# A change to a kernel

A Trainium2 kernel in Tile for eight cores. Each change is traced through the code before it is run; then its result is given, and at the end why.

## The inputs

From the reference program:

~~~python
kernel_name = 'mk_adj_preln_d1_adj_256_335a5b'
_drawn_inputs = setup_float32
def setup_float32(seed: int = 0):
    np.random.seed(seed)
    _w = jnp.asarray
    def _rec_inputs():
        import jax
        import jax.numpy as jnp
        _gk = jax.random.key(0)
        x = -0.000929 + 1 * jax.random.normal(jax.random.fold_in(_gk, 1), (8192, 256), jnp.float32)
        _a = jax.random.bernoulli(jax.random.fold_in(_gk, 2), 0.00390625, (8192, 8192))
        _a = jnp.logical_or(_a, jnp.eye(8192, dtype=bool))
        _af = _a.astype(jnp.float32)
        _af = _af * jax.random.uniform(jax.random.fold_in(_gk, 3), (8192, 8192), jnp.float32, 0.05, 1)
        adj = _af
        return x, adj
    x, adj = _rec_inputs()
    def _L0_gnn_setup():
        import jax, jax.numpy as jnp
        import numpy as np
        N = 4096
        IN = 256
        H = 8
        D = 32
        ALPHA = 0.2
        key = jax.random.key(0)
        ks = jax.random.split(key, 9)
        xav = lambda k, sh: jax.random.normal(k, sh, jnp.float32) * np.float32(np.sqrt(2.0 / (sh[0] + sh[-1])))
        return {'x': jax.random.normal(ks[0], (N, IN), jnp.float32), 'adj_matrix': jax.random.uniform(ks[1], (N, N), jnp.float32), 'W': xav(ks[2], (H * D, IN)), 'We': xav(ks[3], (H, 1)), 'be': jnp.zeros((H,), jnp.float32), 'a_src': xav(ks[4], (H, D)), 'a_dst': xav(ks[5], (H, D)), 'Wr': xav(ks[6], (H * D, IN)), 'br': jnp.zeros((H * D,), jnp.float32)}
    _L0_gnn_all = _L0_gnn_setup()
    _L0_gnn_in = {k: v for k, v in _L0_gnn_all.items() if k in ('W', 'We', 'be', 'a_src', 'a_dst', 'Wr', 'br', )}
    del _L0_gnn_all
    return {
        "x": x,
        "adj": adj,
        "L0_gnn_W": _L0_gnn_in["W"],
        "L0_gnn_We": _L0_gnn_in["We"],
        "L0_gnn_be": _L0_gnn_in["be"],
        "L0_gnn_a_src": _L0_gnn_in["a_src"],
        "L0_gnn_a_dst": _L0_gnn_in["a_dst"],
        "L0_gnn_Wr": _L0_gnn_in["Wr"],
        "L0_gnn_br": _L0_gnn_in["br"],
    }
def setup_float32(seed=0):
    import zlib
    import numpy as np
    out = dict(_drawn_inputs(seed))
    spreads = {'L0_gnn_be': (0.0, 0.8), 'L0_gnn_br': (0.0, 0.1)}
    factors = {'L0_gnn_We': 3.947, 'L0_gnn_a_src': 2.776}
    for name, (base, spread) in spreads.items():
        noise = np.random.default_rng([zlib.crc32(name.encode()), seed]).standard_normal(out[name].shape)
        drawn = base * np.exp(spread * noise) if base else spread * noise
        out[name] = jnp.asarray(drawn.astype(out[name].dtype))
    for name, factor in factors.items():
        out[name] = (out[name] * factor).astype(out[name].dtype)
    return out
def setup_inputs():
    return {k: jnp.asarray(v).astype(jnp.bfloat16) for k, v in setup_float32(0).items()}
~~~

## The kernel

This version passes the check below.

~~~python
import contextlib
import concourse.bass as bass
from concourse import mybir
BF = mybir.dt.bfloat16
F16 = mybir.dt.float16
F32 = mybir.dt.float32
U32 = mybir.dt.uint32
ACT = mybir.ActivationFunctionType
ALU = mybir.AluOpType
AX = mybir.AxisListType
NCORE = 8
N = 8192
R = N // NCORE
NT = R // 128
F = 256
H = 8
D = 32
FH = F + H
TW = FH
PW = F + 2 * H
NP = 32
GQ = 4
HP = NP // GQ
KR = 36
KL = 40
L = 54
KO = L - KR
CG = 18
NS = NP + KR
BIG = 1.0e30
FMIN = 1.17549435e-38
def input_shard_spec():
    return {
        "x": (("core_a", "core_b", "hbm"), None),
        "adj": (("core_a", "core_b", "hbm"), None),
    }
def kernel(tc, ins, outs):
    nc = tc.nc
    x, adj = ins["x"], ins["adj"]
    W, We, be = ins["L0_gnn_W"], ins["L0_gnn_We"], ins["L0_gnn_be"]
    a_src, a_dst = ins["L0_gnn_a_src"], ins["L0_gnn_a_dst"]
    Wr, br = ins["L0_gnn_Wr"], ins["L0_gnn_br"]
    out = outs[0]
    groups = [list(range(NCORE))]
    table = nc.dram_tensor("node_table", [N, TW], BF)
    oall = nc.dram_tensor("out_all", [NT, NCORE, 128, F], BF)
    xrd = nc.dram_tensor("residual", [NT, 128, F], F32)
    lbounce = nc.dram_tensor("lbounce", [NT, 128 * NP], F16)
    adjv = adj[:, :].rearrange("(t p) c -> p t c", p=128)
    es = contextlib.ExitStack()
    with es:
        cst = es.enter_context(tc.sbuf_pool(name="cst", bufs=1))
        pad = es.enter_context(tc.sbuf_pool(name="pad", bufs=2))
        pc = es.enter_context(tc.sbuf_pool(name="pc", bufs=2))
        pO = es.enter_context(tc.sbuf_pool(name="pO", bufs=1))
        ident = cst.tile([128, 128], BF, name="ident")
        nc.gpsimd.memset(ident[:], 0.0)
        nc.gpsimd.affine_select(out=ident[:], in_=ident[:], compare_op=ALU.not_equal, fill=1.0, base=0,
                                pattern=[[-1, 128]], channel_multiplier=1)
        hmask = cst.tile([128, 2, H], BF, name="hmask")
        nc.gpsimd.memset(hmask[:], 1.0)
        nc.gpsimd.affine_select(out=hmask[:], in_=hmask[:], compare_op=ALU.is_ge, fill=0.0, base=0,
                                pattern=[[128, 2], [-D, H]], channel_multiplier=1)
        nc.gpsimd.affine_select(out=hmask[:], in_=hmask[:], compare_op=ALU.is_ge, fill=0.0, base=D - 1,
                                pattern=[[-128, 2], [D, H]], channel_multiplier=-1)
        pks = []
        for hf in range(2):
            pk = cst.tile([128, 4096], U32, name=f"pk{hf}")
            nc.gpsimd.iota(pk[:], pattern=[[1024, 4], [1, 8], [8, 128]], base=hf * 4096, channel_multiplier=0)
            pks.append(pk)
        pcol_i = cst.tile([128, 2], mybir.dt.int32, name="pcol_i")
        nc.gpsimd.iota(pcol_i[:], pattern=[[1, 2]], base=0, channel_multiplier=8)
        pcol = cst.tile([128, 2], F32, name="pcol")
        nc.vector.tensor_copy(pcol[:], pcol_i[:])
        ones1 = cst.tile([1, 128], BF, name="ones1")
        nc.vector.memset(ones1[:], 1.0)
        s_sb = cst.tile([128, NT, H], F32, name="s_sb")
        T = cst.tile([128, NCORE, NT * TW], BF, name="T")
        w_f = cst.tile([128, H], F32, name="w_f")
        with tc.sbuf_pool(name="pa", bufs=1) as pa, tc.sbuf_pool(name="pa2", bufs=3) as pa2, \
                tc.psum_pool(name="ppa", bufs=2) as ppa:
            tb = pa.tile([128, NT, TW], BF, name="tb")
            xs = pa.tile([128, NT, F], BF, name="xs")
            xv = x[:, :].rearrange("(t p) f -> p t f", p=128)
            nc.sync.dma_start(out=xs[:, 0:4, :], in_=xv[:, 0:4, :])
            nc.sync.dma_start(out=xs[:, 4:8, :], in_=xv[:, 4:8, :])
            af = pa.tile([128, 2, 2], BF, name="af")
            nc.scalar.dma_start(out=af[:, 0, :], in_=a_dst[:, :].rearrange("(c q) d -> (q d) c", c=2))
            nc.scalar.dma_start(out=af[:, 1, :], in_=a_src[:, :].rearrange("(c q) d -> (q d) c", c=2))
            w_nat = pa.tile([128, 2, F], BF, name="w_nat")
            nc.sync.dma_start(out=w_nat[:], in_=W[:, :].rearrange("(c p) k -> p c k", p=128))
            wr_nat = pa.tile([128, 2, F], BF, name="wr_nat")
            nc.scalar.dma_start(out=wr_nat[:], in_=Wr[:, :].rearrange("(c p) k -> p c k", p=128))
            brow = pa.tile([1, PW + F], BF, name="brow")
            nc.vector.memset(brow[:], 0.0)
            nc.gpsimd.dma_start(out=brow[:, FH:PW], in_=be[:].unsqueeze(0))
            nc.gpsimd.dma_start(out=brow[:, PW:PW + F], in_=br[:].unsqueeze(0))
            w_bf = pa.tile([128, H], BF, name="w_bf")
            nc.gpsimd.dma_start(out=w_bf[:], in_=We[:, :].rearrange("h o -> o h").to_broadcast([128, H]))
            nc.vector.tensor_copy(w_f[:], w_bf[:])
            ablk = pa.tile([128, 2, 2, H], BF, name="ablk")
            for j in range(2):
                nc.vector.tensor_tensor(ablk[:, :, j, :], hmask[:], af[:, j, :].unsqueeze(2).to_broadcast([128, 2, H]),
                                        op=ALU.mult)
            mv = pa.tile([128, NT, 2], F32, name="mv")
            sd = pa.tile([128, NT], F32, name="sd")
            rs = pa.tile([128, NT], F32, name="rs")
            nb = pa.tile([128, NT], F32, name="nb")
            for q in range(2):
                qs = slice(4 * q, 4 * q + 4)
                for t in range(4 * q, 4 * q + 4):
                    st = pa2.tile([128, 6], F32, name="st")
                    nc.vector.bn_stats(st[:], xs[:, t, :])
                    nc.vector.bn_aggr(mv[:, t, :], st[:])
                nc.vector.tensor_scalar(sd[:, qs], mv[:, qs, 1], 1e-5, None, op0=ALU.add)
                nc.scalar.activation(sd[:, qs], sd[:, qs], ACT.Sqrt)
                nc.vector.reciprocal(rs[:, qs], sd[:, qs])
                nc.vector.scalar_tensor_tensor(nb[:, qs], mv[:, qs, 0], -1.0, rs[:, qs], op0=ALU.mult, op1=ALU.mult)
            wT = pa.tile([128, 2, PW + F], BF, name="wT")
            def weights(src, off):
                for kc in range(2):
                    pt = ppa.tile([128, 2, 128], BF, name="pt")
                    for oc in range(2):
                        nc.tensor.transpose(pt[:, oc, :], src[:, oc, kc * 128:(kc + 1) * 128], ident[:])
                    nc.vector.tensor_copy(wT[:, kc, off:off + F], pt[:].rearrange("p c k -> p (c k)"))
                    if off == 0:
                        pw = ppa.tile([128, 2 * H], F32, name="pw", bufs=1)
                        for oc in range(2):
                            nc.tensor.matmul(pw[:], w_nat[:, oc, kc * 128:(kc + 1) * 128],
                                             ablk[:, oc, :, :].rearrange("p j h -> p (j h)"),
                                             start=oc == 0, stop=oc == 1)
                        nc.vector.tensor_copy(wT[:, kc, F:F + 2 * H], pw[:])
            weights(w_nat, 0)
            yT = pa.tile([128, NT, 2, 128], BF, name="yT")
            tabv = table[:, :].rearrange("(r p t) c -> r p t c", r=NCORE, p=128)
            HT = NT // 2
            incs = []
            with tc.collective(replica_groups=groups, shared_outs=[table[:, :]], sems=1) as cc:
                (rv,) = cc.sems
                for t in range(NT):
                    y = pa2.tile([128, F], BF, name="y")
                    nc.scalar.activation(y[:], xs[:, t, :], ACT.Relu, bias=nb[:, t:t + 1], scale=rs[:, t:t + 1])
                    pt2 = ppa.tile([128, 2, 128], BF, name="pt")
                    for kc in range(2):
                        nc.tensor.transpose(pt2[:, kc, :], y[:, kc * 128:(kc + 1) * 128], ident[:])
                    nc.vector.tensor_copy(yT[:, t, :, :], pt2[:])
                    ph = ppa.tile([128, PW], F32, name="ph")
                    for kc in range(2):
                        nc.tensor.matmul(ph[:], yT[:, t, kc, :], wT[:, kc, 0:PW], start=kc == 0, stop=False)
                    nc.tensor.matmul(ph[:], ones1[:], brow[:, 0:PW], start=False, stop=True)
                    nc.scalar.copy(tb[:, t, 0:F], ph[:, 0:F])
                    nc.vector.tensor_scalar(tb[:, t, F:FH].bitcast(F16), ph[:, F:FH], -6.0e4, 6.0e4,
                                            op0=ALU.max, op1=ALU.min)
                    nc.vector.tensor_copy(s_sb[:, t, :], ph[:, FH:PW])
                    if t % HT == HT - 1:
                        incs.append(cc.remote_dma_broadcast_einops(
                            tabv[:, :, t + 1 - HT:t + 1, :].rearrange("r p t c -> r p (t c)"),
                            tb[:, t + 1 - HT:t + 1, :].rearrange("p t c -> p (t c)"),
                            remote_sem=rv, repeat="R p f -> S R p f"))
                cc.wait_inc(rv, sum(incs), acquire=[table[:, :]])
            weights(wr_nat, PW)
            for t in range(NT):
                pr = ppa.tile([128, F], F32, name="pr")
                for kc in range(2):
                    nc.tensor.matmul(pr[:], yT[:, t, kc, :], wT[:, kc, PW:PW + F], start=kc == 0, stop=False)
                nc.tensor.matmul(pr[:], ident[:], xs[:, t, :], start=False, stop=False)
                nc.tensor.matmul(pr[:], ones1[:], brow[:, PW:PW + F], start=False, stop=True)
                xq = pa2.tile([128, F], F32, name="xq")
                nc.scalar.copy(xq[:], pr[:])
                nc.scalar.dma_start(out=xrd[t, :, :], in_=xq[:])
        pG = es.enter_context(tc.sbuf_pool(name="pG", bufs=7))
        pD = es.enter_context(tc.sbuf_pool(name="pD", bufs=5))
        pM = es.enter_context(tc.sbuf_pool(name="pM", bufs=3))
        psG = es.enter_context(tc.psum_pool(name="psG", bufs=2))
        psA = es.enter_context(tc.psum_pool(name="psA", bufs=2))
        fl = cst.tile([128, 64 + CG + 1], F32, name="fl")
        nc.gpsimd.memset(fl[:], 0.0)
        def load(t, i):
            a_in = pad.tile([128, 2048], BF, name="a_in")
            nc.sync.dma_start(out=a_in[:], in_=adjv[:, t, i * 2048:(i + 1) * 2048])
            return a_in
        def pack(i, a_in, eng=None):
            hi = pks[i // 2][:].bitcast(BF).rearrange("p (c two) -> p c two", two=2)[:, (i % 2) * 2048:(i % 2 + 1) * 2048, 1]
            if eng is None:
                nc.scalar.activation(hi, a_in[:], ACT.Relu)
            else:
                eng.tensor_scalar(hi, a_in[:], 0.0, None, op0=ALU.max)
        def top(i, cands):
            pkf = pks[i // 2][:].bitcast(F32)
            for s in range(16):
                c0 = ((i % 2) * 16 + s) * 128
                nc.vector.max(cands[:, i * 16 + s, :], pkf[:, c0:c0 + 128])
        def merge(t, cands):
            sl = pc.tile([128, NP + KL], F32, name="sl", bufs=8)
            res = pc.tile([128, 168], F32, name="res")
            c4 = cands[:].rearrange("p (a b) k -> p a b k", b=2)
            nc.vector.tensor_tensor(sl[:, 0:NP], c4[:, :, 0, 0], c4[:, :, 1, 0], op=ALU.max)
            nc.vector.tensor_tensor(res[:, 0:32], c4[:, :, 0, 0], c4[:, :, 1, 0], op=ALU.min)
            nc.vector.tensor_copy(res[:, 32:160].rearrange("p (k s) -> p k s", k=2),
                                  cands[:].rearrange("p s k -> p k s")[:, 1:3, :])
            nc.vector.max(res[:, 160:168], cands[:, :, 3:8])
            for r in range(KL // 8):
                o = sl[:, NP + 8 * r:NP + 8 * r + 8]
                nc.vector.max(o, res[:])
                if r < KL // 8 - 1:
                    nc.vector.match_replace(res[:], o, res[:], 0.0)
            nc.vector.tensor_tensor(fl[:, 0:64], fl[:, 0:64], cands[:, :, 7], op=ALU.max)
            nc.vector.tensor_tensor(fl[:, 64:65], fl[:, 64:65], sl[:, NP + KR:NP + KR + 1], op=ALU.max)
            if t % 2:
                nc.vector.tensor_copy(res[:, 0:KR], sl[:, NP:NS][:, ::-1])
                nc.vector.tensor_copy(sl[:, NP:NS], res[:, 0:KR])
            av = sl[:].bitcast(BF).rearrange("p (k two) -> p k two", two=2)[:, 0:NS, 1]
            return sl, av
        def positions(t, sl):
            lu = pc.tile([128, NP], U32, name="lu")
            nc.vector.tensor_scalar(lu[:], sl[:, 0:NP].bitcast(U32), 0x3F9, None, op0=ALU.bitwise_and)
            lf = pc.tile([128, NP], F16, name="lf")
            nc.vector.tensor_copy(lf[:], lu[:])
            nc.scalar.dma_start(out=lbounce[t, :].rearrange("(g p s) -> p g s", g=GQ, p=128),
                                in_=lf[:].rearrange("p (g s) -> p g s", g=GQ))
        def gather_rows(idx):
            g = pD.tile([128, CG, TW], BF, name="GD")
            for k in range(CG):
                nc.gpsimd.indirect_dma_start(
                    out=g[:, k, :], out_offset=None, in_=table[:, :],
                    in_offset=bass.IndirectOffsetOnAxis(ap=idx[:, k:k + 1], axis=0))
            return g
        def gather_first(sl, av):
            ji = pc.tile([128, KR], U32, name="ji", bufs=8)
            nc.vector.tensor_scalar(ji[:], sl[:, NP:NS].bitcast(U32), 0x1FFF, None, op0=ALU.bitwise_and)
            jf = pc.tile([128, CG], F32, name="jf", bufs=4)
            nc.vector.scalar_tensor_tensor(jf[:], av[:, NP + KO:NS], 0.0, ji[:, KO:KR], op0=ALU.is_gt, op1=ALU.mult)
            return gather_rows(ji), jf
        def gather_rest(slB, avB, avA, jfA):
            ji = pc.tile([128, KR], U32, name="ji", bufs=8)
            nc.vector.tensor_scalar(ji[:], slB[:, NP:NS].bitcast(U32), 0x1FFF, None, op0=ALU.bitwise_and)
            jf = pc.tile([128, CG], F32, name="jf", bufs=4)
            nc.vector.scalar_tensor_tensor(jf[:], avB[:, NP:NP + CG], 0.0, ji[:, 0:CG], op0=ALU.is_gt, op1=ALU.mult)
            nc.vector.tensor_tensor(jf[:], jf[:], jfA[:], op=ALU.add)
            idx = pc.tile([128, CG], U32, name="idx", bufs=4)
            nc.vector.tensor_scalar(idx[:], jf[:], float(N - 1), None, op0=ALU.min)
            ov = pc.tile([128, CG], F32, name="ov")
            nc.vector.scalar_tensor_tensor(ov[:], avA[:, NP + KO:NS], 0.0, avB[:, NP:NP + CG], op0=ALU.is_gt, op1=ALU.mult)
            nc.vector.tensor_tensor(fl[:, 65:65 + CG], fl[:, 65:65 + CG], ov[:], op=ALU.max)
            return [gather_rows(idx), gather_rows(ji[:, CG:KR])]
        lists, gds, jfs = {}, {}, {}
        def finish_prep(t, cands):
            lists[t] = merge(t, cands)
            u = t // 2
            if t % 2 == 0:
                g0, jfs[u] = gather_first(*lists[t])
                gds[u] = [g0]
            else:
                gds[u] += gather_rest(*lists[t], lists[t - 1][1], jfs[u])
            positions(t, lists[t][0])
        def new_cands():
            return pc.tile([128, 64, 8], F32, name="cands", bufs=1)
        def prep(t, eng=None):
            cands = new_cands()
            for i in range(4):
                pack(i, load(t, i), eng)
                top(i, cands)
            finish_prep(t, cands)
        def score0(t):
            z = pc.tile([128, NS, H], F32, name="z")
            for h in range(H):
                nc.scalar.activation(z[:, :, h], lists[t][1], ACT.Identity, bias=s_sb[:, t, h:h + 1],
                                     scale=w_f[:, h:h + 1])
            return z
        def mask(t, z):
            mk = pc.tile([128, NS], F32, name="mk")
            nc.vector.tensor_scalar(mk[:], lists[t][1], 0.0, -BIG, op0=ALU.is_le, op1=ALU.mult)
            nc.vector.tensor_tensor(z[:], z[:], mk[:].unsqueeze(2).to_broadcast([128, NS, H]), op=ALU.add)
        def add_target(z, run):
            g, n, z0 = run
            nc.vector.tensor_tensor(z[:, z0:z0 + n, :], z[:, z0:z0 + n, :], g[:, 0:n, F:FH].bitcast(F16), op=ALU.add)
        def onehot_load(t, g):
            bc = pc.tile([128, 128 * HP], F16, name="bc", bufs=4)
            nc.sync.dma_start(out=bc[:], in_=lbounce[t, g * 128 * HP:(g + 1) * 128 * HP].unsqueeze(0)
                              .to_broadcast([128, 128 * HP]))
            return bc
        def onehot_mask(bc):
            oh = pc.tile([128, 2, 128 * HP], BF, name="oh", bufs=3)
            for b in range(2):
                nc.vector.tensor_scalar(oh[:, b, :], bc[:], pcol[:, b:b + 1], None, op0=ALU.is_equal)
            return oh
        def onehot_rows(oh, g):
            G = pG.tile([128, HP, TW], BF, name="G")
            ohv = oh[:].rearrange("p b (e s) -> p b e s", s=HP)
            for s2 in range(HP // 2):
                pg = psG.tile([128, 2, 512], F32, name="pg")
                for q in range(2):
                    s = 2 * s2 + q
                    for b in range(2):
                        blk = 2 * (g * HP + s) + b
                        nc.tensor.matmul(pg[:, q, 0:TW], ohv[:, b, :, s],
                                         T[:, blk // NT, (blk % NT) * TW:(blk % NT + 1) * TW],
                                         start=b == 0, stop=b == 1)
                nc.scalar.copy(G[:, 2 * s2:2 * s2 + 2, :], pg[:, :, 0:TW])
            return G
        def softmax_weights(z):
            nc.vector.scalar_tensor_tensor(z[:], z[:], 0.2, z[:], op0=ALU.mult, op1=ALU.max)
            nm = pc.tile([128, H], F32, name="nm")
            nc.vector.tensor_reduce(nm[:], z[:].rearrange("p k h -> p h k"), axis=AX.X, op=ALU.max, negate=True)
            P2 = pc.tile([128, NS, H, 2], BF, name="P2")
            for h in range(H):
                nc.scalar.activation(P2[:, :, h, :], z[:, :, h].unsqueeze(2).to_broadcast([128, NS, 2]), ACT.Exp,
                                     bias=nm[:, h:h + 1])
            return P2
        def weigh(P2, acc, run, shared):
            g, n, z0 = run
            step = 6 if shared else n
            for c0 in range(0, n, step):
                p2 = P2[:, z0 + c0:z0 + c0 + step, :, :]
                src = g[:, c0:c0 + step, :]
                if not shared:
                    dst = src
                else:
                    M = pM.tile([128, 6, FH], BF, name="M")
                    dst = M[:]
                v = lambda ap: ap[:, :, 0:F].rearrange("p k (h d two) -> p k h d two", h=H, two=2)
                nc.vector.tensor_tensor(v(dst), v(src),
                                        p2.unsqueeze(3).to_broadcast([128, step, H, D // 2, 2]), op=ALU.mult)
                nc.scalar.copy(dst[:, :, F:FH], p2[:, :, :, 0])
                for k in range(step):
                    nc.tensor.matmul(acc[:], ident[:], dst[:, k, 0:FH], start=z0 + c0 + k == 0,
                                     stop=z0 + c0 + k == NS - 1)
        def normalize(t, acc, xr):
            rl = pc.tile([128, H], F32, name="rl")
            nc.vector.reciprocal(rl[:], acc[:, F:FH])
            o1 = pO.tile([128, F], F32, name="o1")
            nc.vector.tensor_tensor(o1[:].rearrange("p (h d) -> p h d", h=H),
                                    acc[:, 0:F].rearrange("p (h d) -> p h d", h=H),
                                    rl[:].unsqueeze(2).to_broadcast([128, H, D]), op=ALU.mult)
            ot = pO.tile([128, F], BF, name="ot", bufs=2)
            nc.vector.tensor_tensor(ot[:], o1[:], xr[:], op=ALU.add)
            with tc.collective(replica_groups=groups, shared_outs=[oall[t, :, :, :]], sems=1) as cc:
                (rv,) = cc.sems
                inc = cc.remote_dma_broadcast_einops(oall[t, :, :, :], ot[:], remote_sem=rv, repeat="R p f -> S R p f")
                cc.wait_inc(rv, inc, acquire=[oall[t, :, :, :]])
        def store(t):
            nc.sync.dma_start(out=out[:, :].rearrange("(r t p) f -> t r p f", r=NCORE, p=128)[t, :, :, :],
                              in_=oall[t, :, :, :])
        prep(0, nc.gpsimd)
        prep(1)
        ET = mybir.EngineType
        def begin(t, g):
            return onehot_rows(onehot_mask(onehot_load(t, g)), g)
        def load_T(r):
            nc.sync.dma_start(out=T[:, r, :], in_=table[r * R:(r + 1) * R, :].rearrange("(p t) c -> p (t c)", p=128))
        with tc.manual_schedule(engines={ET.DVE, ET.Activation, ET.PE}):
            cands = new_cands()
            for i in range(4):
                a_in = load(2, i)
                pack(i, a_in)
                load_T(i)
                top(i, cands)
            finish_prep(2, cands)
            cands = new_cands()
            z = score0(0)
            for i in range(4):
                a_in = load(3, i)
                pack(i, a_in)
                load_T(4 + i)
                top(i, cands)
            finish_prep(3, cands)
            mask(0, z)
            Gs = [begin(0, g) for g in range(GQ)]
            for g in range(GQ):
                add_target(z, (Gs[g], HP, HP * g))
            a_ins = [load(4, 0), load(4, 1)]
            pack(0, a_ins[0])
            pack(1, a_ins[1])
            prev = None
            for t in range(NT):
                u = t + 4
                more, last = u < NT, t == NT - 1
                second = t % 2
                gd = gds[t // 2]
                runs = [(Gs[g], HP, HP * g) for g in range(GQ)]
                runs += [(gd[second], CG, NP), (gd[second + 1], CG, NP + CG)]
                xr = pO.tile([128, F], F32, name="xr", bufs=2)
                nc.sync.dma_start(out=xr[:], in_=xrd[t, :, :])
                if more:
                    a_ins = [load(u, 2), load(u, 3)]
                if t > 1:
                    store(t - 2)
                add_target(z, runs[4])
                add_target(z, runs[5])
                P2 = softmax_weights(z)
                nG = []
                if not last:
                    nG += [begin(t + 1, 0), begin(t + 1, 1)]
                if prev is not None:
                    normalize(*prev)
                if more:
                    cands = new_cands()
                    top(0, cands)
                    pack(2, a_ins[0])
                acc = psA.tile([128, FH], F32, name="acc")
                weigh(P2, acc, runs[0], False)
                weigh(P2, acc, runs[1], False)
                if not last:
                    nz = score0(t + 1)
                if more:
                    top(1, cands)
                    pack(3, a_ins[1])
                weigh(P2, acc, runs[2], False)
                weigh(P2, acc, runs[3], False)
                if not last:
                    nG += [begin(t + 1, 2), begin(t + 1, 3)]
                weigh(P2, acc, runs[4], False)
                if more:
                    top(2, cands)
                weigh(P2, acc, runs[5], second == 0)
                if more and u + 1 < NT:
                    a_ins = [load(u + 1, 0), load(u + 1, 1)]
                    pack(0, a_ins[0])
                    pack(1, a_ins[1])
                if not last:
                    mask(t + 1, nz)
                    for g in range(GQ):
                        add_target(nz, (nG[g], HP, HP * g))
                    z, Gs = nz, nG
                if more:
                    top(3, cands)
                    finish_prep(u, cands)
                prev = (t, acc, xr)
            normalize(*prev)
            store(NT - 2)
            store(NT - 1)
~~~

## The check

Each version is built for the chip and then run in the instruction-level simulator with its race detector on. The run must end, and the outputs must be finite and agree with the reference within bounds. A version can fail by a data race, a semaphore race, a deadlock, NaN or inf, wrong values, a read of memory that it has not written, or a refusal by the build. The simulator fills memory that was never written with NaN and refuses most reads of bytes that still belong to an earlier tile. Tile gives a tile its slot at its first write; tiles of one tag take their slots in the order in which the code first writes them, while other ready work may be reordered; a deadlock over slots is found when the kernel is built.

## Change 1, to the kernel above

~~~diff
--- before.py
+++ after.py
@@ -139,11 +139,11 @@
                 (rv,) = cc.sems
                 for t in range(NT):
                     y = pa2.tile([128, F], BF, name="y")
-                    nc.scalar.activation(y[:], xs[:, t, :], ACT.Relu, bias=nb[:, t:t + 1], scale=rs[:, t:t + 1])
+                    nc.vector.tensor_scalar(y[:], xs[:, t, :], rs[:, t:t + 1], nb[:, t:t + 1], op0=ALU.mult, op1=ALU.add)
                     pt2 = ppa.tile([128, 2, 128], BF, name="pt")
                     for kc in range(2):
                         nc.tensor.transpose(pt2[:, kc, :], y[:, kc * 128:(kc + 1) * 128], ident[:])
-                    nc.vector.tensor_copy(yT[:, t, :, :], pt2[:])
+                    nc.vector.tensor_scalar(yT[:, t, :, :], pt2[:], 0.0, None, op0=ALU.max)
                     ph = ppa.tile([128, PW], F32, name="ph")
                     for kc in range(2):
                         nc.tensor.matmul(ph[:], yT[:, t, kc, :], wT[:, kc, 0:PW], start=kc == 0, stop=False)
@@ -179,12 +179,12 @@
             a_in = pad.tile([128, 2048], BF, name="a_in")
             nc.sync.dma_start(out=a_in[:], in_=adjv[:, t, i * 2048:(i + 1) * 2048])
             return a_in
-        def pack(i, a_in, eng=None):
-            hi = pks[i // 2][:].bitcast(BF).rearrange("p (c two) -> p c two", two=2)[:, (i % 2) * 2048:(i % 2 + 1) * 2048, 1]
-            if eng is None:
-                nc.scalar.activation(hi, a_in[:], ACT.Relu)
-            else:
-                eng.tensor_scalar(hi, a_in[:], 0.0, None, op0=ALU.max)
+        def pack(i, a_in, pieces=1):
+            hi = pks[i // 2][:].bitcast(BF).rearrange("p (c two) -> p c two", two=2)[:, :, 1]
+            w = 2048 // pieces
+            for c0 in range(0, 2048, w):
+                h0 = (i % 2) * 2048 + c0
+                nc.scalar.activation(hi[:, h0:h0 + w], a_in[:, c0:c0 + w], ACT.Relu)
         def top(i, cands):
             pkf = pks[i // 2][:].bitcast(F32)
             for s in range(16):
@@ -255,10 +255,10 @@
             positions(t, lists[t][0])
         def new_cands():
             return pc.tile([128, 64, 8], F32, name="cands", bufs=1)
-        def prep(t, eng=None):
+        def prep(t):
             cands = new_cands()
             for i in range(4):
-                pack(i, load(t, i), eng)
+                pack(i, load(t, i), 2)
                 top(i, cands)
             finish_prep(t, cands)
         def score0(t):
@@ -280,7 +280,7 @@
                               .to_broadcast([128, 128 * HP]))
             return bc
         def onehot_mask(bc):
-            oh = pc.tile([128, 2, 128 * HP], BF, name="oh", bufs=3)
+            oh = pc.tile([128, 2, 128 * HP], BF, name="oh", bufs=4)
             for b in range(2):
                 nc.vector.tensor_scalar(oh[:, b, :], bc[:], pcol[:, b:b + 1], None, op0=ALU.is_equal)
             return oh
@@ -341,11 +341,11 @@
         def store(t):
             nc.sync.dma_start(out=out[:, :].rearrange("(r t p) f -> t r p f", r=NCORE, p=128)[t, :, :, :],
                               in_=oall[t, :, :, :])
-        prep(0, nc.gpsimd)
+        prep(0)
         prep(1)
         ET = mybir.EngineType
-        def begin(t, g):
-            return onehot_rows(onehot_mask(onehot_load(t, g)), g)
+        def masks(t):
+            return [onehot_mask(onehot_load(t, g)) for g in range(GQ)]
         def load_T(r):
             nc.sync.dma_start(out=T[:, r, :], in_=table[r * R:(r + 1) * R, :].rearrange("(p t) c -> p (t c)", p=128))
         with tc.manual_schedule(engines={ET.DVE, ET.Activation, ET.PE}):
@@ -353,19 +353,20 @@
             for i in range(4):
                 a_in = load(2, i)
                 pack(i, a_in)
-                load_T(i)
+                load_T(2 * i)
+                load_T(2 * i + 1)
                 top(i, cands)
             finish_prep(2, cands)
+            z = score0(0)
+            mask(0, z)
+            ohs = masks(0)
+            Gs = [onehot_rows(ohs[g], g) for g in range(GQ)]
             cands = new_cands()
-            z = score0(0)
             for i in range(4):
                 a_in = load(3, i)
                 pack(i, a_in)
-                load_T(4 + i)
                 top(i, cands)
             finish_prep(3, cands)
-            mask(0, z)
-            Gs = [begin(0, g) for g in range(GQ)]
             for g in range(GQ):
                 add_target(z, (Gs[g], HP, HP * g))
             a_ins = [load(4, 0), load(4, 1)]
@@ -390,7 +391,8 @@
                 P2 = softmax_weights(z)
                 nG = []
                 if not last:
-                    nG += [begin(t + 1, 0), begin(t + 1, 1)]
+                    ohs = masks(t + 1)
+                    nG += [onehot_rows(ohs[0], 0), onehot_rows(ohs[1], 1)]
                 if prev is not None:
                     normalize(*prev)
                 if more:
@@ -408,7 +410,7 @@
                 weigh(P2, acc, runs[2], False)
                 weigh(P2, acc, runs[3], False)
                 if not last:
-                    nG += [begin(t + 1, 2), begin(t + 1, 3)]
+                    nG += [onehot_rows(ohs[2], 2), onehot_rows(ohs[3], 3)]
                 weigh(P2, acc, runs[4], False)
                 if more:
                     top(2, cands)
~~~

### Trace

1. Hunks in order.
 - Table loop: `y` moves from an ACT Relu to a DVE mult/add. The clamp at zero moves to the copy `pt2` → `yT`. Tags `y` and `pt` are kept.
 - `pack`: the `eng` option goes and `pieces` arrives; it touches `pks` high halves and `a_in`.
 - `prep`: always ACT, two pieces.
 - `oh`: `bufs` 3 → 4.
 - `begin` becomes `masks(t)` (four `bc`, four `oh`) plus separate `onehot_rows` calls.
 - Opening: `load_T(2*i)` and `load_T(2*i+1)` sit in tile 2's loop; `score0(0)`, `mask(0, z)`, masks and rows come before tile 3's preparation.
 - Main loop: all four masks of t+1 come after `softmax_weights`; rows 0,1 follow at once, rows 2,3 after `weigh(... runs[3] ...)`.

2. `nc.vector.tensor_scalar(y[:], xs[:, t, :], rs[:, t:t + 1], nb[:, t:t + 1], ...)`. Both pointer scalars are F32 [128,1], which meets the Trainium skill's Vector-engine rule that two such scalars share a dtype. `rs` and `nb` are written for both halves `q` before the loop. Everything starts at partition 0. The value is x·rs+nb, as before without the clamp.

3. Is a late clamp the same value? The transposes by `ident` move bf16 values unchanged, and `tensor_scalar(yT..., pt2[:], 0.0, None, op0=ALU.max)` clamps after the bf16 rounding. Rounding keeps sign, so max(round(v),0) equals round(max(v,0)). The fused ACT multiply-add against two fp32 operations differs far below bf16 rounding. The input is one bf16 PSUM tensor, which VectorE may read, and the output is SBUF. The later residual matmul reads the same clamped `yT`. No unclamped reader of `y` remains besides the transposes.

4. `pack`. The view is now [128,4096]. For i=1, pieces=2: w=1024, c0=0 and 1024, h0=2048 and 3072; the writes cover 2048..4095 exactly. For i=2: `pks[1]`, h0=0 and 1024. With pieces=1: w=2048 and h0=(i%2)*2048, the old range. All odd 16-bit halves that `top` reads are written, and the low halves keep the iota. No caller passes `eng` any more: `prep(0)` and `prep(1)` match the new signature, and the manual calls use the default.

5. Space. Growth is one `oh` slot, 2·1024·2 = 4096 bytes. The total, with small tiles rounded to 32 bytes:
 - cst: ident 256, hmask 32, pk 32768, pcol pair 64, ones1 256, s_sb 256, T 33792, w_f 32, fl 352 = 67808.
 - pad: 8192.
 - pc: sl 2304, res 1344, lu 256, lf 128, ji 1280, jf 384, idx 384, ov 192, cands 2048, z 4352, mk 576, bc 8192, oh 16384, nm 64, P2 4352, rl 64 = 42304.
 - pO 1024+1024+2048 = 4096; pG 7·4224 = 29568; pD 5·9504 = 47520; pM 3·3168 = 9504.
 - Sum 208992 bytes. The Trainium skill's SBUF page gives about 208 KiB usable, which leaves about 3,800 bytes. The `pa` pools have closed before pG opens and are far smaller than pG+pD+pM. It fits. PSUM is unaltered: 4 banks of `pg` plus 2 of `acc`.

6. `T`. i = 0..3 gives r = 0,1 / 2,3 / 4,5 / 6,7; all eight blocks are written before the first `onehot_rows`, which reads `blk // NT` from 0 to 7. The old code had the same set, split 4+4. The table itself is acquired by `cc.wait_inc(rv, sum(incs), acquire=[table[:, :]])`.

7. Can four live `oh` tiles block each other? `masks(0)` writes slots 0..3, with no reader needed in between. In iteration t, `masks(t+1)` reuses slots 0..3, so DVE waits for the PE reads by rows (t,0)..(t,3). For t=0 those rows were written in the opening. For t=1, rows (1,0),(1,1) stand early in iteration 0 and rows (1,2),(1,3) after run 3 there, all before iteration 1. Their PE work needs `pg` evacuated by ACT copies placed at the same points. Neither needs a DVE instruction later than `masks(t+1)`. With four slots all four masks precede rows 2,3 without a cycle. At t=6 the last masks are for 7; at t=7 `last` skips both uses.

8. `bc` has four slots, and each is released by the two DVE compares of its own tile, earlier in DVE order than the next set. The reads of `lbounce[t+1]` follow `positions(t+1)`: for 1..3 before the loop, for 4..7 in iterations 0..3, so `masks(4)` at t=3 follows `finish_prep(4)` at t=0.

9. G slots. Sequence numbers 0..3 belong to tile 0 and 4..7 to tile 1; seven slots mean number 7 (row 3 of tile 1) reuses number 0. Its ACT copy waits for `weigh(P2, acc, runs[0], False)` of t=0, earlier in all three engine orders. Numbers 8 and 9 at t=1 reuse numbers 1 and 2, consumed in t=0. No new dependency arises.

10. Opening order. DVE: tops of 2, `finish_prep(2)`, `mask(0, z)`, eight compares, tops of 3, `finish_prep(3)`, `add_target`. ACT: packs 2, the `positions(2)` DMA, `score0(0)`, row copies, packs 3. PE: rows. Does any item wait forward? `score0(0)` needs `lists[0]` and `s_sb`, both early. Row copies need PE, which needs masks and T. Tops of 3 need packs 3, which follow the row copies, which need only the earlier compares. `cands` has one slot; its second set follows `finish_prep(2)`.

11. Do the gathers close a cycle? `gds[0]` holds three GD tiles, t=2 a fourth, t=3 a fifth and sixth; with `bufs=5` the sixth waits for `gds[0][0]`, released after run 4 of t=0. Its consumer is t=3. The moved rows and masks do not read GD, so run 4 of t=0 is reachable; `normalize(0)` and its collective come at t=1. Closed by that position.

12. Values of z. `mask(0, z)` still precedes the four `add_target` calls on the same z, now with tile 3's work between. The six runs still cover slots 0..67, and `start`/`stop` in `weigh` are untouched.

13. Weighing: no fault was met. The riskiest new access is the fourth `oh` write in `masks(t+1)` while rows 2,3 are written much later; `bufs=4` and the previous iteration's rows close it. The space margin of about 3,800 bytes is the second risk. The forecast is a pass.

Verdict before the run: it passes the check (chance of passing: 88 in 100).

### Result

The version passed the check.

## Why change 1 passed

A near version read memory that it had not written, or went out of bounds:

~~~text
concourse.bass_interp.WorkerFailure: Worker process crashed during simulation: 1 (exit code 1), 2 (exit code 1), 3 (exit code 1), 4 (exit code 1), 5 (exit code 1), 6 (exit code 1), 7 (exit code 1), 8 (exit code 1)
Worker 1 raised RuntimeError: Attempt to read data for sbuf tensor T_126 (id: 14) accessed memory that's uninitialized
(The other workers' errors are in this exception's `raised`, and on stderr.)
~~~

From that version to this one:

~~~diff
--- before.py
+++ after.py
@@ -354,5 +354,6 @@
                 a_in = load(2, i)
                 pack(i, a_in)
-                load_T(i)
+                load_T(2 * i)
+                load_T(2 * i + 1)
                 top(i, cands)
             finish_prep(2, cands)
@@ -365,5 +366,4 @@
                 a_in = load(3, i)
                 pack(i, a_in)
-                load_T(4 + i)
                 top(i, cands)
             finish_prep(3, cands)
~~~

The easiest place to break was the opening. `Gs = [onehot_rows(ohs[g], g) for g in range(GQ)]` now comes before tile 3's loop, and those matmuls read `T[:, blk // NT, ...]`.

With `blk = 2 * (g * HP + s) + b`, g=0 reads blocks 0 and 1, g=1 reads 2 and 3, g=2 reads 4 and 5, and g=3 reads 6 and 7. All eight blocks must therefore be written first. `load_T(2 * i)` and `load_T(2 * i + 1)` do this in tile 2's loop, for i = 0..3.

The near version kept `load_T(i)` there and left `load_T(4 + i)` in tile 3's loop, after the rows. Its g=2 and g=3 rows would then read blocks that no earlier line writes. The message says tensor `T_126` "accessed memory that's uninitialized"; it names no instruction, so g=2 as the first reader is likely.

Tile orders a read behind writes that the code has already issued. A load written later cannot supply it. That rule is supported by the code and the message together. The kernel before the change used the split loads safely because `Gs = [begin(0, g) for g in range(GQ)]` stood after both loops.

The other moved parts hold. The clamp is only postponed to the `pt2` copy, and `bufs=4` gives the four masks their slots.

The trace in hindsight. The forecast was right. Step 6 decided it: it listed blocks 0,1 / 2,3 / 4,5 / 6,7 as written before the first `onehot_rows`, and it saw that the old code split the loads 4+4. It did not rank this read as the riskiest access; step 13 named the `oh` slots and the space margin instead. On recount, the 208992 bytes, the margin of about 3,800 bytes, the `G` numbering and the GD order all agree with the code. The result settles, for the build and the simulator, the doubts over space, `oh` slots and opening order; the chip was not run.

To carry over. When a consumer is moved ahead of a loop that also issues loads, compute the full index range that it reads and check that every block's load is written earlier in the code.
